# Softmax denominators accumulated in PSUM instead of through a folding DMA, and weight loads issued from the scalar engine's queue

A Trainium2 kernel in raw Bass, reviewed for correctness before it was run.

## The reference

~~~python
import numpy as np
import jax
import jax.numpy as jnp
def _softmax(x, axis=-1):
    return jax.nn.softmax(x, axis=axis)
def _gelu(x):
    return jax.nn.gelu(x, approximate=True)
def _silu(x):
    return jax.nn.silu(x)
def _sigmoid(x):
    return jax.nn.sigmoid(x)
def _layernorm(x, axis=-1, eps=1e-05):
    m = jnp.mean(x, axis=axis, keepdims=True)
    v = jnp.var(x, axis=axis, keepdims=True)
    return (x - m) / jnp.sqrt(v + eps)
def _scatter_add(tgt, idx, src, axis=0):
    return tgt.at[idx].add(src)
def _segment_sum(src, seg, n):
    return jax.ops.segment_sum(src, seg, n)
kernel_name = 'mk_xattn_ffn_d1_seqx_r4_92d52c'
def setup_inputs(seed: int=0):
    np.random.seed(seed)
    _w = jnp.asarray
    def _rec_inputs():
        import jax
        import jax.numpy as jnp
        _rk = jax.random.key(seed)
        x = 7.22e-05 + 1 * jax.random.normal(jax.random.fold_in(_rk, 1), (16, 256, 512), jnp.float32)
        _lenS = 256 - jax.random.randint(jax.random.fold_in(_rk, 7), (16,), 0, max(1, 256 // 4) + 1, jnp.int32)
        _lenS2 = 256 - jax.random.randint(jax.random.fold_in(_rk, 8), (16,), 0, max(1, 256 // 4) + 1, jnp.int32)
        _ctx_2048P = jax.random.normal(jax.random.fold_in(_rk, 11), (16, 16, 512), jnp.float32)
        _ctx_2048c = jax.random.dirichlet(jax.random.fold_in(_rk, 511), 0.3 * jnp.ones((16,), jnp.float32), (16, 256))
        _ctx_2048t = jnp.einsum('bsk,bkd->bsd', _ctx_2048c, _ctx_2048P)
        _ctx_2048t = _ctx_2048t * jax.lax.rsqrt(jnp.mean(jnp.square(_ctx_2048t)) + 1e-12) * 0.953939
        ctx_2048 = 4.13588e-05 + 0.999923 * (_ctx_2048t + 0.3 * jax.random.normal(jax.random.fold_in(_rk, 611), (16, 256, 512), jnp.float32))
        return (x, ctx_2048)
    x, ctx_2048 = _rec_inputs()
    def _L0_xattn_setup():
        import jax, jax.numpy as jnp
        import numpy as np
        N_HEAD = 8
        key = jax.random.key(seed)
        k1, k2, k3 = jax.random.split(key, 3)
        b, d, m = (4, 256, 512)
        c, n = (256, 512)
        q = jax.random.normal(k1, (b, d, m), dtype=jnp.float32)
        k = jax.random.normal(k2, (d // d * b, d, n), dtype=jnp.float32).reshape(b, d, n)
        v = jax.random.normal(k3, (b, c, n), dtype=jnp.float32)
        return {'q': q, 'k': k, 'v': v}
    _L0_xattn_all = _L0_xattn_setup()
    _L0_xattn_in = {k: v for k, v in _L0_xattn_all.items() if k in ()}
    del _L0_xattn_all
    def _L0_ffn_setup():
        import jax, jax.numpy as jnp
        import numpy as np
        D_MODEL = 512
        D_FF = 2048
        def _act_quant(x):
            scale = 127.0 / jnp.clip(jnp.max(jnp.abs(x), axis=-1, keepdims=True), 1e-05)
            xq = jnp.clip(jnp.round(x * scale), -128.0, 127.0) / scale
            return x + jax.lax.stop_gradient(xq - x)
        def _weight_quant(w):
            scale = 1.0 / jnp.clip(jnp.mean(jnp.abs(w)), 1e-05)
            wq = jnp.clip(jnp.round(w * scale), -1.0, 1.0) / scale
            return w + jax.lax.stop_gradient(wq - w)
        def _bitlinear(x, w):
            return jnp.einsum('bsd,fd->bsf', _act_quant(x), _weight_quant(w))
        key = jax.random.key(seed)
        k_x, k_w1, k_w2 = jax.random.split(key, 3)
        x = jax.random.normal(k_x, (4, 1024, D_MODEL), dtype=jnp.float32)
        W1 = jax.random.normal(k_w1, (D_FF, D_MODEL), dtype=jnp.float32) / np.sqrt(D_MODEL)
        W2 = jax.random.normal(k_w2, (D_MODEL, D_FF), dtype=jnp.float32) / np.sqrt(D_FF)
        return {'x': x, 'W1': W1, 'W2': W2}
    _L0_ffn_all = _L0_ffn_setup()
    _L0_ffn_in = {k: v for k, v in _L0_ffn_all.items() if k in ('W1', 'W2')}
    del _L0_ffn_all
    return {'x': x, 'ctx_2048': ctx_2048, 'L0_ffn_W1': _L0_ffn_in['W1'], 'L0_ffn_W2': _L0_ffn_in['W2']}
def reference(x, ctx_2048, L0_ffn_W1, L0_ffn_W2):
    import jax
    import jax.numpy as jnp
    def _L0_xattn_ref(q, k, v):
        import jax, jax.numpy as jnp
        import numpy as np
        N_HEAD = 8
        b, d, m = q.shape
        c = v.shape[1]
        h = N_HEAD
        qh = q.reshape(b * h, d // h, m)
        kh = k.reshape(b * h, d // h, -1)
        vh = v.reshape(b * h, c // h, -1)
        scale = 1.0 / jnp.sqrt(jnp.asarray(d // h, dtype=q.dtype))
        qk = jnp.einsum('bdm,bdn->bmn', qh, kh) * scale
        sm = jax.nn.softmax(qk, axis=-1)
        ret = jnp.einsum('bmn,bcn->bcm', sm, vh)
        return ret.reshape(b, c, m)
    def _L0_ffn_ref(x, W1, W2):
        import jax, jax.numpy as jnp
        import numpy as np
        D_MODEL = 512
        D_FF = 2048
        def _act_quant(x):
            scale = 127.0 / jnp.clip(jnp.max(jnp.abs(x), axis=-1, keepdims=True), 1e-05)
            xq = jnp.clip(jnp.round(x * scale), -128.0, 127.0) / scale
            return x + jax.lax.stop_gradient(xq - x)
        def _weight_quant(w):
            scale = 1.0 / jnp.clip(jnp.mean(jnp.abs(w)), 1e-05)
            wq = jnp.clip(jnp.round(w * scale), -1.0, 1.0) / scale
            return w + jax.lax.stop_gradient(wq - w)
        def _bitlinear(x, w):
            return jnp.einsum('bsd,fd->bsf', _act_quant(x), _weight_quant(w))
        h = jax.nn.silu(_bitlinear(x, W1))
        return _bitlinear(h, W2)
    x = x + _L0_xattn_ref(_layernorm(x, axis=-1), ctx_2048, ctx_2048)
    x = x + _L0_ffn_ref(_layernorm(x, axis=-1), L0_ffn_W1, L0_ffn_W2)
    return x
_drawn_inputs = setup_inputs
def setup_inputs(seed=0):
    import zlib
    import numpy as np
    out = dict(_drawn_inputs(seed))
    spreads = {}
    factors = {}
    for name, (base, spread) in spreads.items():
        noise = np.random.default_rng([zlib.crc32(name.encode()), seed]).standard_normal(out[name].shape)
        drawn = base * np.exp(spread * noise) if base else spread * noise
        out[name] = jnp.asarray(drawn.astype(out[name].dtype))
    for name, factor in factors.items():
        out[name] = (out[name] * factor).astype(out[name].dtype)
    return out
~~~

## The kernel before

This version passed the check below.

Parts that the change does not touch are left out, as marked.

~~~python
import concourse.bass as bass
from concourse import mybir
from contextlib import ExitStack
from struct import pack, unpack
B, S, D = 16, 256, 512
HEADS = 8
DH = S // HEADS
F = 2048
P = 128
TILES = B * S // P
TH = P // DH
NC = D // P
UNITS = NC * TH
FC = F // D
FG = F // P
RING = 4
MXB = 3
STB = 2
STACK = 16 * 3
EPS = 1e-5
EARLY = 2
MINUS_ONES = unpack("f", pack("HH", 0xBC00, 0xBC00))[0]
OFFSET = 1536.0
MAGIC = 1.5 * 2.0 ** 23 + 0x6600
LEVELS = 127.0
SCALE = DH ** -0.5
Q_UP = 2.0
K_UP = 2.0 ** 13
PLAN = dict(
# ... lines 30 to 32 left out
    aggregate=[-44],
    rstd=[-44],
    xn=[-42],
    key_scale=[-45],
    kh=[-38],
    qh=[-30],
    kl=[-36],
    ql=[-33],
    maxima=[-22, -22, -21, -20, -20, -18, -18, -14, -13, -12, -12, -11, -10, -9, -8, -7],
    ct=[-7],
    ct_evac=[-7],
    ct_low=[-5],
    values=[17, 19, 19, 19],
    sums=[4, 8, 9, 9, 10, 11, 11, 12],
    fold=[13],
    denominators=[19],
    invert=[17],
    attend=[20],
    residual=[19],
    norm2=[22],
    norm2b=[23],
    rstd2=[20],
    xn2=[20],
    absmax2=[25],
    scale2=[25],
    quantise=[25],
    xqt=[27],
    xqt_evac=[26],
# ... lines 61 to 64 left out
    hidden_scale=[34],
    hidden_quantise=[33, 33],
    ht=[36, 39],
    ht_evac=[36, 39],
# ... lines 69 to 91 left out
    store=[56],
)
SHIFT = {}
WEIGHTS = dict(
    load=[-36, -32, -30, -27, -2, 3, 7, 18],
    rows=[-44, -32, -16, -7],
    abs=[-32, -30, -24, -18, -8, -3, 8, 11],
    sum=[-23, 12],
    sum_pe=[-23, 12],
    quantise=[-25, -20, -15, -7, 12, 15, 21, 23],
    convert=[-13, -9, -6, 4, 18, 21, 22, 24],
)
ORDER = {'pool': ['fold', 'hidden_quantise', 'quantise', 'sums', 'xn', 'residual', 'rstd', 'ql', 'finish', 'rstd2', 'xn2',
          'key_rsqrt'],
 'act': ['qh', 'quantise_act', 'tanh', 'kh', 'ht_evac', 'key_squares', 'ct_evac', 'rescale', 'xqt_evac'],
 'dve': ['absmax2', 'gate', 'aggregate', 'hidden_scale_b', 'norm2b', 'hidden_scale', 'scale2_b', 'scale2',
          'invert_b', 'ct_low', 'hidden_scale_d', 'invert_c', 'hidden_max', 'stats_x', 'max_read',
          'invert', 'norm2', 'hidden_scale_c', 'attend', 'key_scale_b', 'key_scale', 'kl', 'moments',
          'moments2'],
 'pe': ['maxima', 'ht', 'values', 'first', 'second', 'ct', 'key_norm', 'denominators', 'xqt'],
 'sp': ['stack_kh', 'xr', 'crow', 'load', 'load_v', 'store', 'stack_ql', 'stack_kl', 'stack_qh']}
def position(step, n, tile):
    return UNITS * tile + PLAN[step][n] + SHIFT.get(step, {}).get(tile, NONE)[n]
NONE = [0] * UNITS
DUE = {}
for _step in PLAN:
    for _tile in reversed(range(TILES)):
        for _n in range(len(PLAN[_step])):
            DUE.setdefault((_step, position(_step, _n, _tile)), []).append((_tile, (_n,) if len(PLAN[_step]) > 1 else ()))
def due(slot, u, step):
    return [(tile - slot.b, n) for tile, n in DUE.get((step, UNITS * slot.b + u), ())]
class Slot:
    def __init__(self, b):
        self.b = b
    def has(self, off):
        return 0 <= self.b + off < TILES
    def at(self, per_tile, off, more):
        return per_tile * (self.b + off) + more
    def lap(self, off, each):
# ... lines 131 to 139 left out
def build(nc, x, ctx_in, values_t, w1t_in, w2t_in, out):
    f32 = mybir.dt.float32
    f16 = mybir.dt.float16
    ALU = mybir.AluOpType
    ACT = mybir.ActivationFunctionType
    AX = mybir.AxisListType
# ... lines 146 to 150 left out
    with stack:
        def sb(name, shape, dt):
            return stack.enter_context(nc.sbuf_tensor(name, shape, dt))
        def pb(name, shape, dt):
            return stack.enter_context(nc.psum_tensor(name, shape, dt))
        def sem(name):
            return stack.enter_context(nc.semaphore(name))
        xs = sb("xs", [P, RING, D], f32)
        xr = sb("xr", [P, 2, D], f32)
        cs = sb("cs", [P, RING, D], f32)
        xn = sb("xn", [P, 2, D], f32)
        qh = sb("qh", [P, 2, D], f16)
        ql = sb("ql", [P, 2, D], f16)
        kh = sb("kh", [P, 2, D], f16)
        kl = sb("kl", [P, 2, D], f16)
        ks = sb("ks", [P, RING, TH, D], f16)
        qs = sb("qs", [P, RING, TH, D], f16)
        squares = sb("squares", [P, D], f16)
        vt = sb("vt", [P, 2, NC, P], f32)
        probs = sb("probs", [P, NC, TH, D], f32)
        sums = sb("sums", [P, 3, TH, D], f32)
        dspread = sb("dspread", [P, D // DH, DH], f32)
        rspread = sb("rspread", [P, D // DH], f32)
        rden = sb("rden", [P, D], f32)
        att = sb("att", [P, 2, D], f32)
        xn2 = sb("xn2", [P, D], f32)
        xqt = sb("xqt", [P, NC, P], f16)
        late = sb("late", [P, 16 * D], f32)
        x1 = late[:, 0:RING * D].rearrange("p (r d) -> p r d", d=D)
        hu = late[:, RING * D:RING * D + F]
        xqm = late[:, 8 * D:10 * D].rearrange("p (r d) -> p r d", d=D)
        th = late[:, 10 * D:12 * D].rearrange("p (r d) -> p r d", d=D)
        ys = late[:, 12 * D:14 * D].rearrange("p (r d) -> p r d", d=D)
        hqt = late[:, 14 * D:16 * D].bitcast(f16).rearrange("p (g t) -> p g t", t=P)
        wraw = late[:, :]
        w1t = sb("w1t", [P, NC, F], f16)
        w2t = sb("w2t", [P, FG, D], f16)
# ... lines 188 to 202 left out
        NEGMU, VEPS, RSTD, KSUM, _, KCLAMP, INVK, ESC = range(8)
        AM, AMC, SQ, HZ = range(3, 7)
        HMAX, HS, HR, QS, FO = range(5)
# ... lines 206 to 255 left out
        kh_done = sem("kh_done")
        qh_done = sem("qh_done")
        mx_done = sem("mx_done")
        max_done = sem("max_done")
        ct_done = sem("ct_done")
        ct_evac = sem("ct_evac")
        ct_low = sem("ct_low")
        vt_loaded = [sem(f"vt_loaded{r}") for r in range(2)]
        st_done = sem("st_done")
        exp_done = sem("exp_done")
        pv_done = sem("pv_done")
        sum_done = sem("sum_done")
        sum_folded = sem("sum_folded")
        dn_done = sem("dn_done")
        xqt_done = sem("xqt_done")
        xqt_evac = sem("xqt_evac")
        f1_done = sem("f1_done")
        tanh_done = sem("tanh_done")
        gate_done = sem("gate_done")
        hq_done = sem("hq_done")
        hqa_done = sem("hqa_done")
        ht_done = sem("ht_done")
        ht_evac = sem("ht_evac")
        f2_done = sem("f2_done")
        y_scaled = sem("y_scaled")
        y_done = sem("y_done")
        w_loaded = [[sem(f"w_loaded{k}{q}") for q in range(NC)] for k in range(2)]
        w_abs = sem("w_abs")
        w_step = sem("w_step")
        WS = 4
# ... lines 286 to 290 left out
        def _(sp):
            def fetch(slot, off):
                r = slot.ring(off)
                t = slot.at(1, off, 0)
                wait(sp, kl_done, slot, 1, off - RING, 1)
                sp.dma_start(cs[:, r, :], ci_t[t, :, :, :]).then_inc(c_loaded[r], 16)
                wait(sp, xn_done, slot, 1, off - RING, 1)
                sp.dma_start(xs[:, r, :], xi_t[t, :, :, :]).then_inc(x_loaded[r], 16)
            def load(slot, off):
                if slot.b + off >= EARLY:
                    fetch(slot, off)
            def load_values(slot, off):
                k = slot.ring(off) % 2
                wait(sp, pv_done, slot, NC, off - 2, NC)
                sp.dma_start(vt[:, k, :, :], values_t[slot.at(1, off, 0), :, :, :]).then_inc(vt_loaded[k], 16)
            def stack_rows(slot, off, part, done, dst, groups, stacked):
                r, k = slot.ring(off), slot.ring(off) % 2
                wait(sp, st_done, slot, UNITS, off - RING, UNITS)
                wait(sp, done, slot, 1, off, 1)
                for g in groups:
                    sp.dma_start(dst[DH * g:DH * (g + 1), r, :, :], part[:, k, :]).then_inc(stacked[r], 16)
            def stack_qh(slot, off):
                stack_rows(slot, off, qh, qh_done, qs, (0, 1), q_stacked)
            def stack_kh(slot, off):
                stack_rows(slot, off, kh, kh_done, ks, (0, 2), k_stacked)
            def stack_ql(slot, off):
                stack_rows(slot, off, ql, ql_done, qs, (2,), q_stacked)
            def stack_kl(slot, off):
                stack_rows(slot, off, kl, kl_done, ks, (1,), k_stacked)
            def residual_rows(slot, off):
                k = slot.ring(off) % 2
                wait(sp, x1_done, slot, 1, off - 2, 1)
                sp.dma_start(xr[:, k, :], x_t[slot.at(1, off, 0), :, :]).then_inc(xr_loaded[k], 16)
            def maxima_rows(slot, off):
                r, k = slot.ring(off), slot.ring(off) % 2
                wait(sp, ct_low, slot, 1, off, 1)
                for a in range(2):
                    sp.dma_start(qs[3 * DH + a:3 * DH + a + 1, r, :, :].rearrange("o h m -> o (h m)"), crow[:, k, a, :]).then_inc(c_stacked[r], 16)
            def store(slot, off):
                k = slot.ring(off) % 2
                wait(sp, y_done, slot, 1, off, 1)
                sp.dma_start(o_t[slot.at(1, off, 0), :, :], ys[:, k, :]).then_inc(y_stored[k], 16)
            def weights_load(k, q):
                part = slice(q * F, (q + 1) * F)
                if k == 1:
                    sp.wait_ge(w_conv, q + 1)
                sp.dma_start(wraw[:, part], (w1t_in, w2t_in)[k][:, part]).then_inc(w_loaded[k][q], 16)
            weights = [(WEIGHTS["load"][NC * k + q], weights_load, k, q) for k in range(2) for q in range(NC)]
            def run(slot):
                steps = {"load": load, "load_v": load_values, "stack_qh": stack_qh, "stack_kh": stack_kh, "stack_ql": stack_ql,
                         "stack_kl": stack_kl, "xr": residual_rows, "crow": maxima_rows, "store": store}
                for u in range(UNITS):
                    for name in ORDER["sp"]:
                        for off, number in due(slot, u, name):
                            steps[name](slot, off, *number)
                    for at, step, *which in weights:
                        if at == UNITS * slot.b + u:
                            step(*which)
            for r in range(2):
                sp.sem_inc(y_stored[r], 16)
            for t in range(EARLY):
                fetch(Slot(t), 0)
            for b in range(-6, TILES + 8):
                run(Slot(b))
            for r in range(2):
                sp.wait_ge(y_stored[r], 16 * (TILES // 2 + 1))
        def users(*steps):
            order = sorted((position(step, n, t), ORDER["pe"].index(step), -t, n, step, done, per_tile * t + m)
                           for step, n, done, per_tile, m in steps for t in range(TILES))
            return {(step, n, -t): (before[5], before[6]) for before, (_, _, t, n, step, _, _) in zip(order, order[1:])}
        BANK_A = users(("key_norm", 0, key_clamped, 1, 1), ("ht", 0, ht_evac, 2, 1), ("ht", 1, ht_evac, 2, 2),
                       ("ct", 0, ct_low, 1, 1), ("xqt", 0, xqt_evac, 1, 1),
                       ("first", 1, gate_done, FC, 2), ("first", 3, gate_done, FC, 4))
        BANK_B = users(("denominators", 0, dn_spread, 1, 1), ("first", 0, gate_done, FC, 1), ("first", 2, gate_done, FC, 3),
                       ("second", 0, y_scaled, 1, 1))
        def bank_free(engine, users, slot, off, step, n=0):
            if (step, n, slot.b + off) in users:
                engine.wait_ge(*users[step, n, slot.b + off])
        @block.gpsimd
        def _(pool):
            pool.memset(idf[:, :], 0.0).then_inc(consts0, 1)
            pool.memset(idh[:, :], 0.0).then_inc(consts0, 1)
            pool.memset(ones[:, :], 1.0).then_inc(consts, 1)
            pool.memset(half[:, :], -0.5).then_inc(consts, 1)
            pool.memset(mx[:, :, :], 0.0).then_inc(consts, 1)
# ... lines 376 to 379 left out
            pool.wait_ge(consts, 5)
            def rstd(slot, off):
                sm = sm1[:, slot.ring(off), :]
                wait(pool, x_moments, slot, 2, off, 2)
# ... lines 384 to 388 left out
            def normalise(slot, off):
# ... lines 390 to 392 left out
                wait(pool, qh_done, slot, 1, off - 2, 1)
                pool.tensor_scalar(xn[:, k, :], xs[:, r, :], sm[:, NEGMU:NEGMU + 1], sm[:, RSTD:RSTD + 1],
                                   ALU.add, ALU.mult).then_inc(xn_done, 1)
            def query_low(slot, off):
                k = slot.ring(off) % 2
                wait(pool, qh_done, slot, 1, off, 1)
                if slot.has(off - 2):
                    pool.wait_ge(q_stacked[slot.ring(off - 2)], slot.lap(off - 2, STACK))
                pool.tensor_tensor(ql[:, k, :], xn[:, k, :], qh[:, k, :], ALU.subtract).then_inc(ql_done, 1)
            def pair_sum(slot, off, n):
                pair, h = divmod(n, TH)
                if h == 0:
                    if pair == 0:
                        wait(pool, dn_done, slot, 1, off - 2, 1)
                    else:
                        wait(pool, sum_folded, slot, 16, off - 1, 16)
                wait(pool, exp_done, slot, UNITS, off, TH * (2 * pair + 1) + h + 1)
                pool.tensor_tensor(sums[:, (slot.ring(off) % 2, 2)[pair], h, :], probs[:, 2 * pair, h, :], probs[:, 2 * pair + 1, h, :],
                                   ALU.add).then_inc(sum_done, 1)
            def fold(slot, off):
                wait(pool, sum_done, slot, 2 * TH, off, 2 * TH)
                pool.dma_start(sums[:, slot.ring(off) % 2, :, :], sums[:, 2, :, :], accum_op=ALU.add).then_inc(sum_folded, 16)
            def residual(slot, off):
                r = slot.ring(off)
                wait(pool, attended, slot, 1, off, 1)
                if slot.b + off == 0:
                    pool.wait_ge(w_conv, NC + 1)
                pool.wait_ge(xr_loaded[r % 2], slot.half(off))
                pool.tensor_tensor(x1[:, r, :], att[:, r % 2, :], xr[:, r % 2, :], ALU.add).then_inc(x1_done, 1)
            def rstd2(slot, off):
                sm = sm2[:, slot.ring(off), :]
                wait(pool, x1_moments, slot, 2, off, 2)
                pool.tensor_tensor(sm[:, RSTD:RSTD + 1], sm[:, VEPS:VEPS + 1], half[:, :], ALU.pow).then_inc(x1_rstd, 1)
            def normalise2(slot, off):
                r = slot.ring(off)
                sm = sm2[:, r, :]
                wait(pool, x1_rstd, slot, 1, off, 1)
                pool.tensor_scalar(xn2[:, :], x1[:, r, :], sm[:, NEGMU:NEGMU + 1], sm[:, RSTD:RSTD + 1],
                                   ALU.add, ALU.mult).then_inc(xn2_done, 1)
            def quantise(slot, off):
                r = slot.ring(off)
                if slot.b + off == 0:
                    pool.wait_ge(w_conv, NC + 3)
                wait(pool, token_scale, slot, 1, off, 1)
                pool.tensor_scalar(xqm[:, r % 2, :], xn2[:, :], sm2[:, r, SQ:SQ + 1], MAGIC, ALU.mult, ALU.add).then_inc(xqm_done, 1)
            def hidden_quantise(slot, off, n):
                if n == 0:
                    wait(pool, hidden_factor, slot, 1, off, 1)
                part = hu[:, 2 * n * D:(2 * n + 1) * D]
                pool.tensor_scalar(part, part, sm3[:, slot.ring(off), QS:QS + 1], MAGIC,
                                   ALU.mult, ALU.add).then_inc(hq_done, 1)
            def finish(slot, off):
                r, k = slot.ring(off), slot.ring(off) % 2
                wait(pool, y_scaled, slot, 1, off, 1)
                pool.tensor_tensor(ys[:, k, :], ys[:, k, :], x1[:, r, :], ALU.add).then_inc(y_done, 1)
            def weights_round(q):
                part = wraw[:, q * F:(q + 1) * F]
                pool.wait_ge(w_step, WS)
                pool.tensor_scalar(part, part, wst[:, 0, 7:8], MAGIC, ALU.mult, ALU.add).then_inc(w_quant[0], 1)
                pool.wait_ge(w_quant[0], 2 * q + 1)
                pool.tensor_scalar(part, part, MAGIC + 1.0, MAGIC - 1.0, ALU.min, ALU.max).then_inc(w_quant[0], 1)
            weights = [(WEIGHTS["quantise"][q], weights_round, q) for q in range(NC)]
            def run(slot):
                steps = {"residual": residual, "rstd2": rstd2, "xn2": normalise2, "quantise": quantise,
                         "hidden_quantise": hidden_quantise, "rstd": rstd,
                         "key_rsqrt": key_rsqrt, "xn": normalise, "ql": query_low, "finish": finish,
                         "sums": pair_sum, "fold": fold}
                for u in range(UNITS):
                    for name in ORDER["pool"]:
                        for off, number in due(slot, u, name):
                            steps[name](slot, off, *number)
                    for at, step, *which in weights:
                        if at == UNITS * slot.b + u:
                            step(*which)
            for b in range(-6, TILES + 8):
                run(Slot(b))
        @block.scalar
        def _(act):
            def exp(slot, u):
                c, h = divmod(u, TH)
                r = slot.ring(0)
                if u == 0:
                    wait(act, k_exponent, slot, 1, 0, 1)
                if h == 0:
                    wait(act, pv_done, slot, NC, -1, c + 1)
                wait(act, sum_done, slot, 2 * TH, -1, TH * (c // 2) + h + 1)
                wait(act, st_done, slot, UNITS, 0, u + 1)
                act.activation(probs[:, c, h, :], st[slot.at(UNITS, 0, u) % STB][:, :], ACT.Exp, scale=sm1[:, r, ESC:ESC + 1]).then_inc(exp_done, 1)
            def key_squares(slot, off):
                r = slot.ring(off)
# ... lines 483 to 491 left out
            def query_high(slot, off):
# ... lines 493 to 495 left out
                wait(act, xn_done, slot, 1, off, 1)
                act.copy(qh[:, k, :], xn[:, k, :]).then_inc(qh_done, 1)
            def hidden_evac(slot, off, g):
                if slot.b + off == 0 and g == 0:
                    act.wait_ge(w_conv, 2 * NC)
                wait(act, ht_done, slot, 2, off, g + 1)
                act.activation(hqt[:, FG // 2 * g:FG // 2 * (g + 1), :], bank_a[:, :].bitcast(f16).rearrange("p (c t) -> p c t", t=P),
                               ACT.Copy, bias=-OFFSET).then_inc(ht_evac, 1)
            def hidden_quantise_act(slot, off, n):
                part = hu[:, (2 * n + 1) * D:(2 * n + 2) * D]
                wait(act, hidden_factor, slot, 1, off, 1)
                act.activation(part, part, ACT.Copy, bias=MAGIC, scale=sm3[:, slot.ring(off), QS:QS + 1]).then_inc(hqa_done, 1)
            def maxima_evac(slot, off):
                wait(act, ct_done, slot, 1, off, 1)
                if slot.has(off - 2):
                    act.wait_ge(c_stacked[slot.ring(off - 2)], slot.lap(off - 2, 32))
                act.copy(crow[:, slot.ring(off) % 2, 0, :], bank_a[0:UNITS, 0:P]).then_inc(ct_evac, 1)
            def tokens_evac(slot, off):
                wait(act, xqt_done, slot, 1, off, 1)
                act.activation(xqt[:, :, :], bank_a[:, 0:D // 2].bitcast(f16).rearrange("p (c t) -> p c t", t=P),
                               ACT.Copy, bias=-OFFSET).then_inc(xqt_evac, 1)
            def tanh(slot, off, fc):
                bank = (bank_b, bank_a)[fc % 2]
                wait(act, f1_done, slot, FC, off, fc + 1)
                wait(act, gate_done, slot, FC, off, fc - 1)
                if fc == 0:
                    wait(act, token_step, slot, 1, off, 1)
                act.activation(th[:, fc % 2, :], bank[:, :], ACT.Tanh,
                               scale=sm2[:, slot.ring(off), HZ:HZ + 1]).then_inc(tanh_done, 1)
            def rescale(slot, off):
                r, k = slot.ring(off), slot.ring(off) % 2
                wait(act, f2_done, slot, FC, off, FC)
                wait(act, out_factor, slot, 1, off, 1)
                act.wait_ge(y_stored[k], slot.half(off))
                act.activation(ys[:, k, :], bank_b[:, :], ACT.Copy, scale=sm3[:, r, FO:FO + 1]).then_inc(y_scaled, 1)
            def weights_abs(k, q):
                act.wait_ge(w_loaded[k][q], 16)
                if q + k:
                    act.wait_ge(w_abs, NC * k + q)
                act.activation(w2t[:, 0:NC, :], wraw[:, q * F:(q + 1) * F].rearrange("p (c d) -> p c d", d=D), ACT.Abs,
                               accum_out=wst[:, k, q:q + 1]).then_inc(w_abs, 1)
            def weights_convert(k, q):
                act.wait_ge(w_quant[k], 2 * q + 2)
                dst = w1t[:, q:q + 1, :].rearrange("p c f -> p (c f)") if k == 0 else w2t[:, NC * q:NC * (q + 1), :].rearrange("p g d -> p (g d)")
                act.activation(dst, low_half(wraw[:, q * F:(q + 1) * F]), ACT.Copy, bias=-OFFSET).then_inc(w_conv, 1)
            weights = ([(WEIGHTS["abs"][NC * k + q], weights_abs, k, q) for k in range(2) for q in range(NC)] +
                       [(WEIGHTS["convert"][NC * k + q], weights_convert, k, q) for k in range(2) for q in range(NC)])
            def run(slot):
                steps = {"ct_evac": maxima_evac, "key_squares": key_squares,
                         "kh": key_high, "qh": query_high, "ht_evac": hidden_evac,
                         "xqt_evac": tokens_evac, "tanh": tanh, "rescale": rescale,
                         "quantise_act": hidden_quantise_act}
                for u in range(UNITS):
                    if slot.has(0):
                        exp(slot, u)
                    for name in ORDER["act"]:
                        for off, number in due(slot, u, name):
                            steps[name](slot, off, *number)
                    for at, step, *which in weights:
                        if at == UNITS * slot.b + u:
                            step(*which)
            for b in range(-6, TILES + 8):
                run(Slot(b))
        @block.vector
        def _(dve):
# ... lines 561 to 569 left out
            def moments(slot, off):
# ... lines 571 to 573 left out
                dve.tensor_scalar(sm[:, NEGMU:NEGMU + 1], mv1[:, r, 0:1], -1.0, None, ALU.mult).then_inc(x_moments, 1)
                dve.tensor_scalar(sm[:, VEPS:VEPS + 1], mv1[:, r, 1:2], EPS, Q_UP ** -2, ALU.add, ALU.mult).then_inc(x_moments, 1)
            def key_scale(slot, off):
                sm = sm1[:, slot.ring(off), :]
# ... lines 578 to 587 left out
                wait(dve, kh_done, slot, 1, off, 1)
                dve.scalar_tensor_tensor(out=kl[:, k, :], in0=cs[:, r, :], scalar=sm1[:, r, INVK:INVK + 1],
                                         in1=kh[:, k, :], op0=ALU.mult, op1=ALU.subtract).then_inc(kl_done, 1)
            def maximum(slot, off, m):
                c, h = divmod(m, TH)
                wait(dve, mx_done, slot, UNITS, off, m + 1)
                dve.reduce_max(mx[:, slot.ring(off), NC * h + c:NC * h + c + 1], mxp[slot.at(UNITS, off, m) % MXB][:, :], axis=AX.X).then_inc(max_done, 1)
            def maximum_low(slot, off):
                k = slot.ring(off) % 2
                wait(dve, ct_evac, slot, 1, off, 1)
                dve.tensor_tensor(crow[:, k, 1, :], bank_a[0:UNITS, 0:P], crow[:, k, 0, :], ALU.subtract).then_inc(ct_low, 1)
            def invert(slot, off):
                wait(dve, dn_done, slot, 1, off, 1)
                dve.transpose(dspread[:, :, :].rearrange("p a b -> p (a b)"), bank_b[:, :]).then_inc(dn_spread, 1)
            def invert_b(slot, off):
                wait(dve, dn_spread, slot, 1, off, 1)
                dve.reciprocal(rspread[:, :], dspread[:, :, 0]).then_inc(dn_inverted, 1)
            def invert_c(slot, off):
                wait(dve, dn_inverted, slot, 1, off, 1)
                dve.transpose(rden[:, :], rspread[:, :].unsqueeze(2).to_broadcast([P, D // DH, DH])).then_inc(rden_done, 1)
            def attend(slot, off):
                k = slot.ring(off) % 2
                wait(dve, pv_done, slot, NC, off, NC)
                wait(dve, rden_done, slot, 1, off, 1)
                dve.tensor_tensor(att[:, k, :], pv[:, :], rden[:, :], ALU.mult).then_inc(attended, 1)
# ... lines 613 to 621 left out
            def moments2(slot, off):
# ... lines 623 to 625 left out
                dve.tensor_scalar(sm[:, NEGMU:NEGMU + 1], mv2[:, r, 0:1], -1.0, None, ALU.mult).then_inc(x1_moments, 1)
                dve.tensor_scalar(sm[:, VEPS:VEPS + 1], mv2[:, r, 1:2], EPS, None, ALU.add).then_inc(x1_moments, 1)
            def absmax2(slot, off):
                sm = sm2[:, slot.ring(off), :]
                wait(dve, xn2_done, slot, 1, off, 1)
                dve.tensor_reduce(out=sm[:, AM:AM + 1], in_=xn2[:, :], axis=AX.X, op=ALU.max,
                                  apply_absolute_value=True).then_inc(token_max, 1)
            def scale2(slot, off):
                sm = sm2[:, slot.ring(off), :]
# ... lines 635 to 641 left out
            def gate(slot, off, fc):
# ... lines 643 to 647 left out
                dve.scalar_tensor_tensor(out=hu[:, w], in0=th[:, fc % 2, :], scalar=1.0, in1=bank[:, :],
                                         op0=ALU.add, op1=ALU.mult).then_inc(gate_done, 1)
            def hidden_max(slot, off, fc):
                wait(dve, gate_done, slot, FC, off, fc + 1)
                dve.tensor_reduce(out=hmx[:, slot.ring(off), fc:fc + 1], in_=hu[:, fc * D:(fc + 1) * D], axis=AX.X, op=ALU.max,
                                  apply_absolute_value=True).then_inc(hidden_parts, 1)
            def hidden_scale(slot, off):
                r = slot.ring(off)
# ... lines 656 to 675 left out
            def weights_scale(k):
                w = wst[:, k, :]
                dve.wait_ge(w_abs, NC * (k + 1))
                dve.tensor_reduce(out=w[:, 4:5], in_=w[:, 0:4], axis=AX.X, op=ALU.add).then_inc(w_step, 1)
                dve.wait_ge(w_sum, k + 1)
                dve.tensor_scalar(w[:, 6:7], pv[:, 0:1], 1.0 / (F * D), 1e-5, ALU.mult, ALU.max).then_inc(w_step, 1)
# ... lines 682 to 684 left out
            def weights_clamp(q):
                part = wraw[:, q * F:(q + 1) * F]
                dve.wait_ge(w_step, 2 * WS)
                dve.tensor_scalar(part, part, wst[:, 1, 7:8], 1.0, ALU.mult, ALU.min).then_inc(w_quant[1], 1)
                dve.wait_ge(w_quant[1], 2 * q + 1)
                dve.tensor_scalar(part, part, -1.0, MAGIC, ALU.max, ALU.add).then_inc(w_quant[1], 1)
            def weights_rows(k):
                rows = ks[3 * DH:P, k, :, :].rearrange("p h m -> p (h m)").bitcast(f32)
# ... lines 693 to 715 left out
        def _(pe):
            pe.wait_ge(consts, 5)
            def scores(slot, u):
                c, h = divmod(u, TH)
                r = slot.ring(0)
                if u == 0:
                    if slot.b < RING:
                        pe.wait_ge(minus_ones, slot.b + 1)
                    pe.wait_ge(c_stacked[r], slot.lap(0, 32))
                wait(pe, exp_done, slot, UNITS, 0, u + 1 - STB)
                pe.matmul(st[slot.at(UNITS, 0, u) % STB][:, :], ks[0:3 * DH + 2, r, h, c * P:(c + 1) * P], qs[0:3 * DH + 2, r, h, :],
                          start=True, stop=True).then_inc(st_done, 1)
            def maxima(slot, off, m):
                c, h = divmod(m, TH)
                r = slot.ring(off)
                if m == 0:
                    pe.wait_ge(k_stacked[r], slot.lap(off, STACK))
                    pe.wait_ge(q_stacked[r], slot.lap(off, STACK))
                wait(pe, max_done, slot, UNITS, off, m + 1 - MXB)
                pe.matmul(mxp[slot.at(UNITS, off, m) % MXB][:, :], qs[0:3 * DH, r, h, c * P:(c + 1) * P], ks[0:3 * DH, r, h, :],
                          start=True, stop=True).then_inc(mx_done, 1)
            def values(slot, off, c):
                k = slot.ring(off) % 2
                wait(pe, exp_done, slot, UNITS, off, TH * (c + 1))
                if c == 0:
                    if slot.b + off == 0:
                        pe.wait_ge(w_step, 2 * WS)
                    pe.wait_ge(vt_loaded[k], slot.half(off))
                    wait(pe, attended, slot, 1, off - 1, 1)
                for h in range(TH):
                    last = pe.matmul(pv[DH * h:DH * (h + 1), :], vt[:, k, c, DH * h:DH * (h + 1)], probs[:, c, h, :],
                                     start=(c == 0), stop=(c == NC - 1), skip_group_check=True)
                last.then_inc(pv_done, 1)
            def denominators(slot, off):
                wait(pe, sum_folded, slot, 16, off, 16)
                bank_free(pe, BANK_B, slot, off, "denominators")
                for h in range(TH):
                    last = pe.matmul(bank_b[DH * h:DH * (h + 1), :], ones[:, 0:DH], sums[:, slot.ring(off) % 2, h, :],
                                     start=True, stop=True, skip_group_check=True)
                last.then_inc(dn_done, 1)
            def hidden_transpose(slot, off, g):
                wait(pe, hq_done, slot, 2, off, g + 1)
                wait(pe, hqa_done, slot, 2, off, g + 1)
                bank_free(pe, BANK_A, slot, off, "ht", g)
                for j in range(FG // 2):
                    f = FG // 2 * g + j
                    last = pe.transpose(bank_a[:, :].bitcast(f16)[:, j * P:(j + 1) * P],
                                        low_half(hu[:, f * P:(f + 1) * P]), idh[:, :])
                last.then_inc(ht_done, 1)
            def second(slot, off, g):
                if slot.b + off == 0:
                    pe.wait_ge(w_conv, NC + g + 1)
                wait(pe, ht_evac, slot, 2, off, g // 2 + 1)
                if g == 0:
                    bank_free(pe, BANK_B, slot, off, "second", 0)
                for j in range(NC):
                    f = NC * g + j
                    last = pe.matmul(bank_b[:, :], hqt[:, f, :], w2t[:, f, :], start=(f == 0), stop=(f == FG - 1))
                last.then_inc(f2_done, 1)
            def key_norm(slot, off):
                wait(pe, sq_done, slot, 1, off, 1)
                bank_free(pe, BANK_A, slot, off, "key_norm", 0)
                pe.matmul(bank_a[:, 0:1], ones[:, :], sm1[:, slot.ring(off), KSUM:KSUM + 1], start=True, stop=True).then_inc(norm_done, 1)
            def maxima_transpose(slot, off):
                wait(pe, max_done, slot, UNITS, off, UNITS)
                bank_free(pe, BANK_A, slot, off, "ct", 0)
                pe.transpose(bank_a[:, 0:P], mx[:, slot.ring(off), :], idf[:, :]).then_inc(ct_done, 1)
            def tokens_transpose(slot, off):
                wait(pe, xqm_done, slot, 1, off, 1)
                bank_free(pe, BANK_A, slot, off, "xqt", 0)
                for j in range(NC):
                    last = pe.transpose(bank_a[:, 0:D // 2].bitcast(f16)[:, j * P:(j + 1) * P],
                                        low_half(xqm[:, slot.ring(off) % 2, j * P:(j + 1) * P]), idh[:, :])
                last.then_inc(xqt_done, 1)
            def first(slot, off, fc):
                bank, before = ((bank_b, BANK_B), (bank_a, BANK_A))[fc % 2]
                if fc == 0:
                    if slot.b + off == 0:
                        pe.wait_ge(w_conv, NC)
                    wait(pe, xqt_evac, slot, 1, off, 1)
                bank_free(pe, before, slot, off, "first", fc)
                for j in range(NC):
                    last = pe.matmul(bank[:, :], xqt[:, j, :], w1t[:, j, fc * D:(fc + 1) * D], start=(j == 0), stop=(j == NC - 1))
                last.then_inc(f1_done, 1)
            def weights_sum(k):
                pe.wait_ge(w_step, WS * k + 1)
                pe.matmul(pv[:, 0:1], ones[:, :], wst[:, k, 4:5], start=True, stop=True).then_inc(w_sum, 1)
            weights = [(WEIGHTS["sum_pe"][k], weights_sum, k) for k in range(2)]
            def run(slot):
# ... lines 805 to 818 left out
def kernel(x, ctx_2048, L0_ffn_W1, L0_ffn_W2):
# ... lines 820 to 825 left out
    for name, a in (("x", x), ("ctx", ctx_2048), ("values_t", tiles.transpose(0, 3, 2, 1)),
# ... lines 827 to 829 left out
        args.append(nc.dram_tensor(name, arrays[name].shape, mybir.dt.from_np(arrays[name].dtype), kind="ExternalInput").ap())
    args.append(nc.dram_tensor("out", x.shape, mybir.dt.float32, kind="ExternalOutput").ap())
# ... lines 832 to 834 left out
~~~

## The change

The change removes the accumulating DMA that folded the second pair of exponential sums into the first. The PE now multiplies both pairs by ones and accumulates them in `bank_b`, with `start` on pair 0 and `stop` on pair 1, so `sums` shrinks from three slots to two and `sum_folded` goes away. The eight weight-chunk loads move from the SP queue to the ACT queue. That relieves SP of the waits on `w_conv` and puts the loads beside the ACT steps that consume the chunks.

~~~diff
--- before.py
+++ after.py
@@ -43,10 +43,9 @@
     ct_evac=[-7],
     ct_low=[-5],
     values=[17, 19, 19, 19],
     sums=[4, 8, 9, 9, 10, 11, 11, 12],
-    fold=[13],
-    denominators=[19],
+    denominators=[17, 17],
     invert=[17],
     attend=[20],
     residual=[19],
     norm2=[22],
@@ -100,9 +99,9 @@
     sum_pe=[-23, 12],
     quantise=[-25, -20, -15, -7, 12, 15, 21, 23],
     convert=[-13, -9, -6, 4, 18, 21, 22, 24],
 )
-ORDER = {'pool': ['fold', 'hidden_quantise', 'quantise', 'sums', 'xn', 'residual', 'rstd', 'ql', 'finish', 'rstd2', 'xn2',
+ORDER = {'pool': ['hidden_quantise', 'quantise', 'sums', 'xn', 'residual', 'rstd', 'ql', 'finish', 'rstd2', 'xn2',
           'key_rsqrt'],
  'act': ['qh', 'quantise_act', 'tanh', 'kh', 'ht_evac', 'key_squares', 'ct_evac', 'rescale', 'xqt_evac'],
  'dve': ['absmax2', 'gate', 'aggregate', 'hidden_scale_b', 'norm2b', 'hidden_scale', 'scale2_b', 'scale2',
           'invert_b', 'ct_low', 'hidden_scale_d', 'invert_c', 'hidden_max', 'stats_x', 'max_read',
@@ -167,9 +166,9 @@
         qs = sb("qs", [P, RING, TH, D], f16)
         squares = sb("squares", [P, D], f16)
         vt = sb("vt", [P, 2, NC, P], f32)
         probs = sb("probs", [P, NC, TH, D], f32)
-        sums = sb("sums", [P, 3, TH, D], f32)
+        sums = sb("sums", [P, 2, TH, D], f32)
         dspread = sb("dspread", [P, D // DH, DH], f32)
         rspread = sb("rspread", [P, D // DH], f32)
         rden = sb("rden", [P, D], f32)
         att = sb("att", [P, 2, D], f32)
@@ -264,9 +263,8 @@
         st_done = sem("st_done")
         exp_done = sem("exp_done")
         pv_done = sem("pv_done")
         sum_done = sem("sum_done")
-        sum_folded = sem("sum_folded")
         dn_done = sem("dn_done")
         xqt_done = sem("xqt_done")
         xqt_evac = sem("xqt_evac")
         f1_done = sem("f1_done")
@@ -329,24 +327,15 @@
             def store(slot, off):
                 k = slot.ring(off) % 2
                 wait(sp, y_done, slot, 1, off, 1)
                 sp.dma_start(o_t[slot.at(1, off, 0), :, :], ys[:, k, :]).then_inc(y_stored[k], 16)
-            def weights_load(k, q):
-                part = slice(q * F, (q + 1) * F)
-                if k == 1:
-                    sp.wait_ge(w_conv, q + 1)
-                sp.dma_start(wraw[:, part], (w1t_in, w2t_in)[k][:, part]).then_inc(w_loaded[k][q], 16)
-            weights = [(WEIGHTS["load"][NC * k + q], weights_load, k, q) for k in range(2) for q in range(NC)]
             def run(slot):
                 steps = {"load": load, "load_v": load_values, "stack_qh": stack_qh, "stack_kh": stack_kh, "stack_ql": stack_ql,
                          "stack_kl": stack_kl, "xr": residual_rows, "crow": maxima_rows, "store": store}
                 for u in range(UNITS):
                     for name in ORDER["sp"]:
                         for off, number in due(slot, u, name):
                             steps[name](slot, off, *number)
-                    for at, step, *which in weights:
-                        if at == UNITS * slot.b + u:
-                            step(*which)
             for r in range(2):
                 sp.sem_inc(y_stored[r], 16)
             for t in range(EARLY):
                 fetch(Slot(t), 0)
@@ -401,18 +390,12 @@
                 pool.tensor_tensor(ql[:, k, :], xn[:, k, :], qh[:, k, :], ALU.subtract).then_inc(ql_done, 1)
             def pair_sum(slot, off, n):
                 pair, h = divmod(n, TH)
                 if h == 0:
-                    if pair == 0:
-                        wait(pool, dn_done, slot, 1, off - 2, 1)
-                    else:
-                        wait(pool, sum_folded, slot, 16, off - 1, 16)
+                    wait(pool, dn_done, slot, 2, off - 1, pair + 1)
                 wait(pool, exp_done, slot, UNITS, off, TH * (2 * pair + 1) + h + 1)
-                pool.tensor_tensor(sums[:, (slot.ring(off) % 2, 2)[pair], h, :], probs[:, 2 * pair, h, :], probs[:, 2 * pair + 1, h, :],
+                pool.tensor_tensor(sums[:, pair, h, :], probs[:, 2 * pair, h, :], probs[:, 2 * pair + 1, h, :],
                                    ALU.add).then_inc(sum_done, 1)
-            def fold(slot, off):
-                wait(pool, sum_done, slot, 2 * TH, off, 2 * TH)
-                pool.dma_start(sums[:, slot.ring(off) % 2, :, :], sums[:, 2, :, :], accum_op=ALU.add).then_inc(sum_folded, 16)
             def residual(slot, off):
                 r = slot.ring(off)
                 wait(pool, attended, slot, 1, off, 1)
                 if slot.b + off == 0:
@@ -455,9 +438,9 @@
             def run(slot):
                 steps = {"residual": residual, "rstd2": rstd2, "xn2": normalise2, "quantise": quantise,
                          "hidden_quantise": hidden_quantise, "rstd": rstd,
                          "key_rsqrt": key_rsqrt, "xn": normalise, "ql": query_low, "finish": finish,
-                         "sums": pair_sum, "fold": fold}
+                         "sums": pair_sum}
                 for u in range(UNITS):
                     for name in ORDER["pool"]:
                         for off, number in due(slot, u, name):
                             steps[name](slot, off, *number)
@@ -527,8 +510,13 @@
                 wait(act, f2_done, slot, FC, off, FC)
                 wait(act, out_factor, slot, 1, off, 1)
                 act.wait_ge(y_stored[k], slot.half(off))
                 act.activation(ys[:, k, :], bank_b[:, :], ACT.Copy, scale=sm3[:, r, FO:FO + 1]).then_inc(y_scaled, 1)
+            def weights_load(k, q):
+                part = slice(q * F, (q + 1) * F)
+                if k == 1:
+                    act.wait_ge(w_conv, q + 1)
+                act.dma_start(wraw[:, part], (w1t_in, w2t_in)[k][:, part]).then_inc(w_loaded[k][q], 16)
             def weights_abs(k, q):
                 act.wait_ge(w_loaded[k][q], 16)
                 if q + k:
                     act.wait_ge(w_abs, NC * k + q)
@@ -537,9 +525,10 @@
             def weights_convert(k, q):
                 act.wait_ge(w_quant[k], 2 * q + 2)
                 dst = w1t[:, q:q + 1, :].rearrange("p c f -> p (c f)") if k == 0 else w2t[:, NC * q:NC * (q + 1), :].rearrange("p g d -> p (g d)")
                 act.activation(dst, low_half(wraw[:, q * F:(q + 1) * F]), ACT.Copy, bias=-OFFSET).then_inc(w_conv, 1)
-            weights = ([(WEIGHTS["abs"][NC * k + q], weights_abs, k, q) for k in range(2) for q in range(NC)] +
+            weights = ([(WEIGHTS["load"][NC * k + q], weights_load, k, q) for k in range(2) for q in range(NC)] +
+                       [(WEIGHTS["abs"][NC * k + q], weights_abs, k, q) for k in range(2) for q in range(NC)] +
                        [(WEIGHTS["convert"][NC * k + q], weights_convert, k, q) for k in range(2) for q in range(NC)])
             def run(slot):
                 steps = {"ct_evac": maxima_evac, "key_squares": key_squares,
                          "kh": key_high, "qh": query_high, "ht_evac": hidden_evac,
@@ -596,9 +585,9 @@
                 k = slot.ring(off) % 2
                 wait(dve, ct_evac, slot, 1, off, 1)
                 dve.tensor_tensor(crow[:, k, 1, :], bank_a[0:UNITS, 0:P], crow[:, k, 0, :], ALU.subtract).then_inc(ct_low, 1)
             def invert(slot, off):
-                wait(dve, dn_done, slot, 1, off, 1)
+                wait(dve, dn_done, slot, 2, off, 2)
                 dve.transpose(dspread[:, :, :].rearrange("p a b -> p (a b)"), bank_b[:, :]).then_inc(dn_spread, 1)
             def invert_b(slot, off):
                 wait(dve, dn_spread, slot, 1, off, 1)
                 dve.reciprocal(rspread[:, :], dspread[:, :, 0]).then_inc(dn_inverted, 1)
@@ -745,14 +734,15 @@
                 for h in range(TH):
                     last = pe.matmul(pv[DH * h:DH * (h + 1), :], vt[:, k, c, DH * h:DH * (h + 1)], probs[:, c, h, :],
                                      start=(c == 0), stop=(c == NC - 1), skip_group_check=True)
                 last.then_inc(pv_done, 1)
-            def denominators(slot, off):
-                wait(pe, sum_folded, slot, 16, off, 16)
-                bank_free(pe, BANK_B, slot, off, "denominators")
+            def denominators(slot, off, pair):
+                wait(pe, sum_done, slot, 2 * TH, off, TH * (pair + 1))
+                if pair == 0:
+                    bank_free(pe, BANK_B, slot, off, "denominators", 0)
                 for h in range(TH):
-                    last = pe.matmul(bank_b[DH * h:DH * (h + 1), :], ones[:, 0:DH], sums[:, slot.ring(off) % 2, h, :],
-                                     start=True, stop=True, skip_group_check=True)
+                    last = pe.matmul(bank_b[DH * h:DH * (h + 1), :], ones[:, 0:DH], sums[:, pair, h, :],
+                                     start=(pair == 0), stop=(pair == 1), skip_group_check=True)
                 last.then_inc(dn_done, 1)
             def hidden_transpose(slot, off, g):
                 wait(pe, hq_done, slot, 2, off, g + 1)
                 wait(pe, hqa_done, slot, 2, off, g + 1)
~~~

## The check

The check is the build for the chip, then a run in the instruction-level simulator with its race detector on. The run must end, and the outputs must be finite and agree with the reference within bounds. The ways it can end:

A. it passes
B. a data race: two accesses to the same memory (SBUF, PSUM or DRAM) that nothing orders, a PSUM bank conflict among them
C. a semaphore race: a wait that different increments can meet, or an increment or clear that is not ordered with a wait and can change what the wait sees
D. deadlock or hang: instructions wait on each other for ever, whether the build finds the cycle, the simulator stops, or the run times out
E. NaN or inf turns up in an output or on the way
F. wrong values: finite, but they differ from the reference by more than the check allows
G. a read of memory that was never written or still holds another tile's data, or an access out of bounds
H. the build refuses the kernel: no space, an operand or instruction that the hardware rules do not allow, or a check of the builder such as low-precision accumulation
I. the chip stops the program with an error

## The review, before the run

Constants: `UNITS` = 16, `TH` = 4, `NC` = 4, `TILES` = 32. Each engine walks positions `UNITS * slot.b + u` upward from -96 and emits its steps in that order.

**Weight loads on ACT (least trusted).** The load and its first consumer, `weights_abs`, now sit in one in-order stream. `weights_abs(k, q)` begins with `act.wait_ge(w_loaded[k][q], 16)`. The only increment of that semaphore is `act.dma_start(wraw[:, part], ...).then_inc(w_loaded[k][q], 16)`, so the load must precede the abs in ACT's program. The `WEIGHTS` table is unchanged:

- k=0: load -36, -32, -30, -27; abs -32, -30, -24, -18. Every load comes first.
- k=1, q=0: load -2, abs -8. The abs comes first.
- k=1, q=1: load 3, abs -3. The abs comes first.
- k=1, q=2: load 7, abs 8. Correct order.
- k=1, q=3: load 18, abs 11. The abs comes first.

At position -8 (slot -1, u = 8) ACT reaches `weights_abs(1, 0)` and waits for `w_loaded[1][0]` to reach 16. The DMA that would raise it is emitted at position -2 of the same stream. The Trainium skill's PSUM page calls the ScalarE queue strict FIFO, so nothing later can overtake the wait.

The order of the `weights` list (load, abs, convert) decides only ties within one `u`, so it does not help. In the old version SP issued this load independently. Its guard `w_conv >= 1` was met by ACT's convert at -13, so SP could supply the data while ACT waited at -8.

ACT stops there for good. `ct_evac` of tile 0 (position -7) is never issued, so `ct_low`, `c_stacked` and `scores` never proceed, and no output is stored.

**`w_conv` guard.** Load (1,0) needs `w_conv >= 1`, and convert (0,0) stands at -13 on ACT, so that guard could be met. The order of load and abs alone causes the stall.

**`sums` reuse.** Pool writes `sums[:, pair, h, :]` after `wait(pool, dn_done, slot, 2, off - 1, pair + 1)`. PE increments `dn_done` once per pair, after the last of four matmuls that read that slot. That makes two increments per tile, 64 in all. Safe.

**`sum_done` waits.** Pair p waits for 8t + 4(p+1), and pool produces 4 per pair in order. The old `exp` wait on `sum_done` still protects `probs`. Safe.

**`bank_b`.** Pairs 0 and 1 share position 17, and `due` returns them in sequence, so no other bank user comes between them. Pair 0 takes `bank_free`. The next user waits on `dn_spread`, which follows `wait(dve, dn_done, slot, 2, off, 2)`. Safe.

**Accumulation flags.** The skill's PSUM page says a starting matmul clears written bits over the bank for only the quadrants it writes. Each `h` writes its own 32 partitions, so the four starts do not disturb each other, and pair 1 adds onto pair 0. `values` already uses this pattern with `skip_group_check=True`.

**Moving denominators from 19 to 17 on PE.** This could form a cycle with `gate` and `invert` only if a `first` step on `bank_b` lay at 34 or 35, in the hidden plan lines. `hidden_scale` at 34 and `ht` at 36 make that unlikely. It would also be a hang.

**Names and shapes.** `fold` is gone from `PLAN`, `ORDER` and `steps`, and no visible use of `sum_folded` remains. `sums` takes 16 KiB per partition instead of 24. The operands of the denominator matmul are otherwise unchanged.

**Races and numerics.** Load (1,q) still waits for convert (0,q) before overwriting `wraw`. Adding the pairs in fp32 PSUM is equivalent to the DMA accumulate. No read of unwritten data was found before the stall.

Chances: A 2%, B 1%, C 1%, D 93%, E 0.5%, F 0.5%, G 0.5%, H 1%, I 0.5%.

Forecast: D.

## The result

The version deadlocked.

~~~text
DeadlockException: Deadlock detected!
simulate(): machine quiescent with 14 timeline(s) still parked — deadlock:
  core 0 I-2301: parked on SemWait { wait: SyncWait { sync_type: semaphore, id: 190, ant_name: Some("w_loaded10"), wait_mode: sem_ge_imm, wait_value: Some(16), wait_reg: None }, receive_overhead_ns: 4 }
  core 0 I-5311: parked on SemWait { wait: SyncWait { sync_type: semaphore, id: 165, ant_name: Some("ct_evac"), wait_mode: sem_ge_imm, wait_value: Some(1), wait_reg: None }, receive_overhead_ns: 7 }
  core 0 I-5313: parked on DeviceAcquire { device: Engine { engine: DVE, component: WAIT_STAGE }, role: OTHER, parts: DeviceParts { mask: 65535, mode: 0 } }
  core 0 I-5315: parked on DeviceAcquire { device: Engine { engine: DVE, component: WAIT_STAGE }, role: OTHER, parts: DeviceParts { mask: 65535, mode: 0 } }
  core 0 I-5317: parked on DeviceAcquire { device: Engine { engine: DVE, component: WAIT_STAGE }, role: OTHER, parts: DeviceParts { mask: 65535, mode: 0 } }
  core 0 I-81: parked on SemWait { wait: SyncWait { sync_type: semaphore, id: 166, ant_name: Some("ct_low"), wait_mode: sem_ge_imm, wait_value: Some(1), wait_reg: None }, receive_overhead_ns: 0 }
  core 0 I-8429: parked on DeviceAcquire { device: Engine { engine: PE, component: WAIT_STAGE }, role: OTHER, parts: DeviceParts { mask: 65535, mode: 0 } }
  core 0 I-8429: parked on SemWait { wait: SyncWait { sync_type: semaphore, id: 163, ant_name: Some("max_done"), wait_mode: sem_ge_imm, wait_value: Some(18), wait_reg: None }, receive_overhead_ns: 29 }
  core 0 I-8431: parked on DeviceAcquire { device: Engine { engine: PE, component: WAIT_STAGE }, role: OTHER, parts: DeviceParts { mask: 65535, mode: 0 } }
  core 0 I-8433: parked on DeviceAcquire { device: Engine { engine: PE, component: WAIT_STAGE }, role: OTHER, parts: DeviceParts { mask: 65535, mode: 0 } }
  core 0 I-8435: parked on DeviceAcquire { device: Engine { engine: PE, component: WAIT_STAGE }, role: OTHER, parts: DeviceParts { mask: 65535, mode: 0 } }
  core 0 I-947: parked on SemWait { wait: SyncWait { sync_type: semaphore, id: 161, ant_name: Some("qh_done"), wait_mode: sem_ge_imm, wait_value: Some(3), wait_reg: None }, receive_overhead_ns: 8 }
  Core 0: ACT waits for an instruction of its own.
  Core 0: ACT is stuck at I-2301 (EventSemaphore, just before kernel.py:523): w_loaded10 (Sem190) is 0 and must be >= 16. ACT I-2314 (DMACopy, kernel.py:518) would add 16, but comes 8 instructions after this wait, on the same engine.
[cut]
~~~

## The repair

A later version passed the same check. Against the failing version:

~~~diff
--- before.py
+++ after.py
@@ -86,19 +86,19 @@
     stack_kh=[-22],
     stack_ql=[-14],
     stack_kl=[-20],
     xr=[6],
     crow=[4],
     store=[56],
 )
 SHIFT = {}
 WEIGHTS = dict(
-    load=[-36, -32, -30, -27, -2, 3, 7, 18],
+    load=[-56, -55, -54, -53, -12, -8, -5, 5],
     rows=[-44, -32, -16, -7],
     abs=[-32, -30, -24, -18, -8, -3, 8, 11],
     sum=[-23, 12],
     sum_pe=[-23, 12],
     quantise=[-25, -20, -15, -7, 12, 15, 21, 23],
     convert=[-13, -9, -6, 4, 18, 21, 22, 24],
 )
 ORDER = {'pool': ['hidden_quantise', 'quantise', 'sums', 'xn', 'residual', 'rstd', 'ql', 'finish', 'rstd2', 'xn2',
           'key_rsqrt'],
~~~

## Why

The change moves `weights_load` from SP to ACT but leaves the `WEIGHTS` positions as they were. ACT's `run` walks positions upward from -96 and emits each weight step where `if at == UNITS * slot.b + u:` holds. Those numbers therefore fix the order in ACT's single program.

Place the two steps for chunk 0 of the second weight matrix first.
- The waiter is `weights_abs(1, 0)`. Its position is -8 (`abs` entry 4; slot -1, u = 8), and it opens with `act.wait_ge(w_loaded[k][q], 16)`.
- The holder is `weights_load(1, 0)`. Its position is -2 (`load` entry 4; slot -1, u = 14), and its `.then_inc(w_loaded[k][q], 16)` is the semaphore's only increment.

The waiter comes first in ACT's order, so ACT waits for an instruction that it cannot reach. The tool says the same: "ACT waits for an instruction of its own", with `w_loaded10` at 0 and the DMACopy that would add 16 "8 instructions after this wait, on the same engine".

The list order load, abs, convert decides only ties at one position, so it does not help. Before the change, SP issued load (1,0) from its own program. Its guard `w_conv >= 1` was met by ACT's convert (0,0) at -13, ahead of the abs at -8.

The other parked entries follow from this stall.
- ACT's `ct_evac` of tile 0 is at -7, after -8. DVE therefore stops in `maximum_low` of tile 0 on `ct_evac >= 1`.
- SP stops in `crow` of tile 0 (position 4) on `ct_low >= 1`.
- PE waits for `max_done >= 18`. By the formula in `at`, 16·1 + 4 + 1 - 3 = 18, which is maximum 4 of tile 1 at -20 + 16 = -4. DVE performs those reductions and is stopped.
- Pool waits for `qh_done >= 3`. This fits `ql` of tile 2 at -33 + 32 = -1. ACT's `qh` of tile 2 is at -30 + 32 = 2, which it never reaches.

The repair changes only the `load` list, to `[-56, -55, -54, -53, -12, -8, -5, 5]`. On ACT, load (1,q) must lie after convert (0,q), because of `act.wait_ge(w_conv, q + 1)`, and before abs (1,q). The three positions, in the order convert, load, abs, are now:
- q=0: -13, -12, -8
- q=1: -9, -8, -3
- q=2: -6, -5, 8
- q=3: 4, 5, 11

Both waits now look back to earlier ACT instructions. This cures the cycle and does not silence a check.

With the abs positions kept, the load entries that had to move are those for (1,0), (1,1) and (1,3). The old numbers put abs (1,1) at -3 before its load at 3, and abs (1,3) at 11 before its load at 18. Moving (1,0) alone should stop ACT again at abs (1,1) (not run). Entry (1,2) already stood in order: convert -6, load 7, abs 8. The four first-matrix entries also preceded their abs steps, so moving them earlier has nothing to do with the deadlock.

The new denominators, the two-slot `sums` and the removal of `sum_folded` are untouched by the repair and pass in the later version. The evidence does not settle whether moving only the three necessary entries would pass (not run), or what the other moves do to timing.

## On a chip

The kernel would hang on a chip too, because the wait and the only increment that can meet it lie in the wrong order in one engine's program. This rests on the code and on the architecture overview of the Trainium skill, which gives each engine its own instruction stream and program counter. No chip run is shown.

## The review in hindsight

The review named the fault and the letter. The deciding step was to ask, once load and abs shared an engine, whether the untouched table still put each load first, and to compare it entry by entry: "k=1, q=0: load -2, abs -8. The abs comes first." The tool names the same semaphore and the same order on ACT.

It also checked the two things that might have excused the order. The sequence of the `weights` list matters only within one position, and the `w_conv` guard could be met by convert (0,0) at -13. It correctly said that `ct_evac` of tile 0 would never be issued, which is what DVE was parked on.

It left some doubt on the denominators' move from 19 to 17 because plan lines are left out above. The repaired version passes with that move in place, which closes the doubt.

One small point: the appeal to the ScalarE queue being strict FIFO was not the strongest support. The stalled instruction is a semaphore wait in ACT's program, and its place ahead of the DMA in that same program is enough.

## What to carry to other kernels

When an instruction that raises a semaphore moves to the engine that waits on that semaphore, a dependence that two programs could meet in either order comes to depend on program order as well; the wait itself is still needed, because a DMA completes some time after it is issued. List the emission positions of producer and consumer for every trip, and require that each producer come first. Check the producer's own guards the same way: here each load of the second matrix had to lie after one ACT step and before another. A schedule table that the change leaves alone still needs this check, because it was written for a different assignment of steps to engines.
